# A change to a kernel

A Trainium2 kernel in raw Bass. Each change is traced through the code before it is run; then its result is given, and at the end why.

## The inputs

From the reference program:

~~~python
kernel_name = 'mk_audio_tower_d1_tok_audfeat768_r4_b19ad9'
~~~

The reference program's inputs, by name, type and shape:

~~~text
x: float32 [32, 125, 192]
L0_tok_w: float32 [192, 1]
L0_tok_b: float32 [1]
L0_attn_w_qkv: float32 [576, 192]
L0_attn_b_qkv: float32 [576]
L0_attn_w_proj: float32 [192, 192]
L0_attn_b_proj: float32 [192]
L0_attn_sw_qkv: float32 [576]
L0_attn_sw_proj: float32 [192]
L0_attn_s_a1: float32 [1]
L0_attn_s_attn: float32 [1]
L0_attn_s_a2: float32 [1]
L0_attn_s_a3: float32 [1]
L0_ffn_scale: float32 [192]
L0_ffn_gate_w: float32 [16, 192]
L0_ffn_gate_b: float32 [16]
L0_ffn_w1: float32 [16, 192, 384]
L0_ffn_b1: float32 [16, 384]
L0_ffn_w2: float32 [16, 192, 192]
L0_ffn_b2: float32 [16, 192]
~~~

## The kernel

This version passes the check below. Parts that the changes do not touch are left out, as marked.

~~~python
from contextlib import ExitStack
import numpy as np
import concourse.bass as bass
from concourse import mybir
ALU = mybir.AluOpType
ACT = mybir.ActivationFunctionType
AX = mybir.AxisListType.X
F32 = mybir.dt.float32
F16 = mybir.dt.float16
BF16 = mybir.dt.bfloat16
I8 = mybir.dt.int8
I16 = mybir.dt.int16
I32 = mybir.dt.int32
U16 = mybir.dt.uint16
B, N, C = 32, 125, 192
KEEP = 88
H, DH = 12, 16
E, FF = 16, 192
T = B * KEEP
TT = T // 128
NQ = B // 4
NT = 3 * NQ
MAIN = 96
TAIL = 32
HC = 3
CA, CB = 128, C - 128
XS = 16.0
WS = 64.0
LN_EPS = 1e-5
C0 = 0.35815147
TINY = 2.0 ** -60
# ... lines 32 to 34 left out
def audio_tower(nc, x, tok_w, tok_b, w_qkv, b_qkv, w_proj, b_proj, sw_qkv, sw_proj, s_a1, s_attn,
                s_a2, s_a3, ffn_scale, gate_w, gate_b, w1, b1, w2, b2, out):
    ctx = ExitStack()
    with ctx:
# ... lines 39 to 61 left out
        xT = carve([3, 4 * MAIN], F16, 2)
        qk8 = carve([6, 384], I8, 1)
# ... lines 64 to 66 left out
        vacc = carve([2, C], F32, 4)
# ... lines 68 to 74 left out
        fwT = sb("fwT", [MAIN, T], F16)
        gws = sb("gws", [128, 4, E], F16)
        stage = sb("stage", [128, 2, 1536], F32)
        S_u = sb("S_u", [128, H, KEEP], I8)
        S_w = sb("S_w", [128, H, KEEP], U16)
# ... lines 80 to 82 left out
        S_sq = sb("S_sq", [128, H, KEEP], F32)
        S_e = sb("S_e", [128, H, KEEP], F32)
# ... lines 85 to 90 left out
        pTs = sb("pTs", [128, H, 128], BF16)
# ... lines 92 to 99 left out
        idf = sb("idf", [128, 128], F32)
        idh = sb("idh", [128, 128], F16)
        idb = sb("idb", [128, 128], BF16)
        ones = sb("ones", [128, 128], F32)
        lower = sb("lower", [N, N], F32)
        iota = sb("iota", [N, MAIN], F32)
        score = sb("score", [N, B], F32)
        scoreb = sb("scoreb", [N, B], F32)
        rank = sb("rank", [N, B], F32)
        sc = sb("sc", [128, 8], F32)
        inv = sb("inv", [128, 4], F32)
        kf = sb("kf", [128, 24], F32)
        ki = sb("ki", [128, 4], I32)
        one_row = sb("one_row", [128, 1], F32)
        one_ws = sb("one_ws", [128, 1], F32)
        qkA = sb("qkA", [128, 6], F32)
        qkB = sb("qkB", [128, 6], F32)
        sw_n = sb("sw_n", [MAIN, 8], F32)
        isw_n = sb("isw_n", [MAIN, 8], F32)
        vA = sb("vA", [128, C], F32)
        vB = sb("vB", [128, C], F32)
        pA = sb("pA", [128, C], F32)
        pB = sb("pB", [128, C], F32)
# ... lines 123 to 125 left out
        mv2 = sb("mv2", [128, NT, 2], F32)
        rs = sb("rs", [128, 6, NT], F32)
        b2s = sb("b2s", [MAIN, C], F16)
# ... lines 129 to 138 stand in the diff
        pick = [buf[0:N, :, :].rearrange("p a b -> p (a b)").bitcast(F32)[:, 0:4 * MAIN].rearrange("p (b n) -> p b n", b=4)
                for buf in (S_pow, S_p)]
        used[0] = 0
# ... lines 142 to 145 left out
        aw = [carve([2, 2 * FF], F16, 2) for _ in range(2)]
        aT = [carve([2, 384], F16, 2) for _ in range(2)]
# ... lines 148 to 164 left out
        fwide = S_sq[:, :, :].rearrange("p a b -> p (a b)")[:, 0:TT * 48].bitcast(F16).rearrange("p (t r) -> p t r", t=TT)
        extra = sb("extra", [128, 3 * E + C], F32)
        stb = sb("stb", [128, NT, 6], F32)
        pS = pb("pS", [128, 4, 512], F32)
        pP = pb("pP", [128, 2, 1024], BF16)
        pO = pb("pO", [128, 512], F32)
        pX = pb("pX", [128, 512], F32)
        proj_ps = pP[:, 1, 512:896].bitcast(F32)
        s_all = pS[:, :, 0:HC * KEEP]
        u_all = S_u[:, :, :].rearrange("p (j c) m -> p j (c m)", j=4)
# ... lines 175 to 183 stand in the diff
        hid_ps = [pS[:, 0:2, 0:2 * FF], pS[:, 2:4, 0:2 * FF]]
        aT_ps = [b[:, 0:384].bitcast(F16).rearrange("p (e n) -> p e n", e=2) for b in (pX, pO)]
        sum_ps = [pP[:, i, :].bitcast(F32)[:, 0:C] for i in range(2)]
        names = """tok_loaded small_loaded pads_zeroed nat_loaded nat8 nat_wide zeroed wt_ps wt_done consts
            iota_ready masks_ready
            scored score_ready diag_ready bcast tied ranked picked gathered evac_x stat_a stat_b var1 root1 rstd1
            norm1 high1 low1 pool_steps xT_tail xr_filled xr_drained qk_cast v_8 v_cast
            scores_ready u_ready max_ready w_ready g_ready rho_ready pow_ready sq_ready e_ready
            sum_ready sum1_ready ln_ready y_ready ratio_ready rb_ready p_ready pT_ready pTs_ready o_ready
            o8_ready oq_ready proj_ready pr_a pr_b resid stats2
# ... lines 194 to 201 left out
        stage_loaded = [sem(f"stage_loaded{i}") for i in range(2)]
# ... lines 203 to 205 left out
        K_UQ, K_X, K_IX, K_GB, K_C, K_NB2, K_KK, K_CO, K_TINY, K_LNE = range(10)
        def k(col):
            return kf[:, col:col + 1]
# ... lines 209 to 310 left out
        def _(pool):
            pool.memset(qkA[:, :], 0.0).then_inc(s["pads_zeroed"], 1)
            pool.memset(qkB[:, :], 0.0).then_inc(s["pads_zeroed"], 1)
            pool.memset(extra[:, :], 0.0).then_inc(s["extra_zero"], 1)
            for t in (idf, idh, idb):
# ... lines 316 to 319 left out
            for t in (idf, idh, idb):
                pool.affine_select(out=t[:, :], in_=t[:, :], compare_op=ALU.not_equal, fill=1.0, base=0,
                                   pattern=[[-1, 128]], channel_multiplier=1).then_inc(s["masks_ready"], 1)
            pool.affine_select(out=lower[:, :], in_=lower[:, :], compare_op=ALU.is_gt, fill=0.0, base=0,
                               pattern=[[-1, N]], channel_multiplier=1).then_inc(s["masks_ready"], 1)
            pool.iota(iota[:, :], [[1, MAIN]], base=0, channel_multiplier=0,
# ... lines 326 to 338 stand in the diff
                                                    (gws[0:CB, 3, :], extra[0:CB, E:2 * E], gws[0:CB, 2, :]),
                                                    (gws[96:128, 3, :], extra[96:128, 2 * E:3 * E], gws[96:128, 3, :]),
                                                    (b2s[64:MAIN, :], extra[64:MAIN, 3 * E:], b2s[64:MAIN, :]))):
                    pool.wait_ge(s["extra_low"], done)
                    pool.tensor_tensor(dst, a, b, ALU.subtract).then_inc(s["extra_low"], 1)
            def low_expert(m, e, r, half):
                st, done = stage_in[r][:, half, :], m * 10 + 5 * half
                pool.wait_ge(s["stage_high"], m * 3 + 3)
                for k_, (rows, kind, ws, at, width) in enumerate(((slice(0, 128), 0, w1s, 0, 384), (slice(0, CB), 2, w1s, 384, 384),
                                                                  (slice(96, 128), 3, w1s, 1152, 384), (slice(0, 128), 0, w2s, 768, C),
                                                                  (slice(0, CB), 2, w2s, 960, C))):
                    if k_ or half:
# ... lines 351 to 370 stand in the diff
                low_halves(pool, xw, xn, s["low1"])
            def settled():
                pool.sem_inc(s["pool_steps"], 1)
            def cast_qk(q, r):
                for c in range(2 * HC):
                    pool.wait_ge(s["xr_drained"], 11 * q + (4 + c))
                    settled()
                    pool.tensor_copy((qT, kT)[c // HC][r][:, c % HC, :], qk8[:, c, :]).then_inc(s["qk_cast"], 1)
            def cast_v(q, r, h):
                pool.wait_ge(s["v_8"], 2 * q + (h + 1))
                settled()
                for b in range(2):
                    pool.tensor_copy(vq[r][:, 2 * h + b, :, 0:DH],
                                     v8[0:MAIN, 2 * h + b, :].rearrange("p (h d) -> p h d", d=DH)).then_inc(s["v_cast"], 1)
# ... lines 385 to 389 left out
            def slot(st, n, q):
                i, rn = st % 3, (st // 3 + 1) % 2
                if 2 <= st <= NT + 1:
                    pool.wait_ge(s["o8_ready"], n - 1)
                    if st >= 3:
# ... lines 395 to 411 stand in the diff
                    if i == 2:
                        cast_v(q + 1, rn, 0)
                        cast_v(q + 1, rn, 1)
                if i == 2 and st // 3 + 2 < NQ:
                    low_x(q + 2)
            tile_slots(pool, slot)
            for q in range(NQ):
# ... lines 419 to 422 left out
            pool.wait_ge(s["fw_high"], 2)
            pool.tensor_tensor(fwide[:, :, 32:32 + E], fw2[:, :, :], fwide[:, :, 0:E],
                               ALU.subtract).then_inc(s["fw_low"], 1)
# ... lines 426 to 441 stand in the diff
                               ACT.Copy).then_inc(s["stage_high"], 1)
                act.wait_ge(s["stage_scaled"], m + 1)
                act.activation(w2s[:, 0:4:2, bass.ds(e, 2), :].rearrange("p k e f -> p e k f"),
                               stage_in[r][:, :, 768:1152].rearrange("p e (k f) -> p e k f", k=2),
                               ACT.Copy).then_inc(s["stage_high"], 1)
            def high_w1(e, r):
# ... lines 448 to 478 stand in the diff
                act.activation(u_all, s_all, ACT.Identity, scale=k(K_UQ)).then_inc(s["u_ready"], 1)
# ... lines 480 to 486 stand in the diff
                i, nxt = st % 3, st // 3 + 1 < NQ
                if st < NT:
                    act.wait_ge(s["w_ready"], n + 1)
                    act.wait_ge(s["pow_ready"], n)
                    act.activation(S_g[:, :, :], S_w[:, :, :], ACT.Identity, scale=k(K_IX),
                                   bias=k(K_GB)).then_inc(s["g_ready"], 1)
                if nxt and i == 1:
                    quant_qk(q + 1, 0)
                if st < NT - 1:
                    quant_scores(n + 1)
                if nxt and i == 1:
                    quant_qk(q + 1, 1)
                if 2 <= st <= NT + 1:
                    act.wait_ge(s["o_ready"], n - 1)
# ... lines 501 to 510 stand in the diff
                        act.wait_ge(s["ratio_ready"], n)
                    act.activation(S_sq[:, :, :], S_rho[:, :, :], ACT.Square, bias=k(K_NB2)).then_inc(s["sq_ready"], 1)
                if nxt and i == 1:
                    quant_qk(q + 1, 2)
                if 1 <= st <= NT:
# ... lines 516 to 518 left out
                    act.activation(pTs[0:KEEP, 0:8, :].rearrange("p h n -> p (h n)"), pP[0:KEEP, 0, :],
                                   ACT.Copy).then_inc(s["pTs_ready"], 1)
                    act.wait_ge(s["pT_ready"], 2 * n)
                    act.activation(pTs[0:KEEP, 8:12, :].rearrange("p h n -> p (h n)"), pP[0:KEEP, 1, 0:512],
                                   ACT.Copy).then_inc(s["pTs_ready"], 1)
                if nxt and i == 1:
                    quant_qk(q + 1, 3)
                    quant_qk(q + 1, 4)
# ... lines 527 to 533 stand in the diff
                if nxt and i == 1:
                    quant_qk(q + 1, 5)
                if st < NT:
                    act.wait_ge(s["ln_ready"], n + 1)
                    act.activation(S_sq[:, :, :], S_sq[:, :, :], ACT.Exp, scale=-1.0).then_inc(s["y_ready"], 1)
# ... lines 539 to 543 left out
            for q in range(NQ):
# ... lines 545 to 547 left out
                act.activation(tw[:, :, 0:C], ts_[:, :, :], ACT.Copy).then_inc(s["high2"], 1)
# ... lines 549 to 552 left out
            for col in (0, 64):
                act.activation(fwide[:, :, col:col + E], fw2[:, :, :], ACT.Copy).then_inc(s["fw_high"], 1)
            for g in range(3):
                act.wait_ge(s["fwT_filled"], g + 1)
                m = min(8, TT - 8 * g)
                act.activation(fwT[:, 1024 * g:1024 * g + 128 * m], fwT_psum[g][:, 0:128 * m],
                               ACT.Copy).then_inc(s["fwT_ready"], 1)
            def pair(st, p, it):
# ... lines 561 to 571 left out
                if 2 <= st <= 8 * TT + 1:
# ... lines 573 to 575 left out
                    act.activation(aT[r], aT_ps[r], ACT.Copy).then_inc(s["aTs_ready"], 1)
            pair_slots(act, pair)
        @block.vector
        def _(dve):
            chain = [0]
            def link(ins):
                chain[0] += 1
                ins.then_inc(s["dve_chain"], 1)
                dve.wait_ge(s["dve_chain"], chain[0])
            dve.wait_ge(s["tok_loaded"], 16)
            for b in range(B):
# ... lines 587 to 590 left out
                dve.tensor_tensor_reduce(junk[b % 10], x_in[:, b, :], wtok[:, :], 1.0, 0.0, ALU.mult, ALU.add,
# ... lines 592 to 594 left out
            dve.tensor_scalar(scoreb[:, :], score[:, :], sc[0:N, 0:1], None, ALU.add).then_inc(s["score_ready"], 1)
            link(dve.reciprocal(inv[:, :], sc[:, 1:5]))
            link(dve.reciprocal(isw_n[:, :], sw_n[:, :]))
            dve.wait_ge(s["nat_loaded"], 32)
            for j in range(6):
# ... lines 600 to 641 stand in the diff
                    n = 3 * q + i
                    if n >= 3:
                        dve.wait_ge(s["stat_b"], n - 2)
                    dve.bn_stats(st6[:, i, :], xsel[:, n, :]).then_inc(s["stat_a"], 1)
                for i in range(3):
                    n = 3 * q + i
                    dve.wait_ge(s["stat_a"], n + 1)
                    dve.bn_aggr(mv[:, n, :], st6[:, i, :]).then_inc(s["stat_b"], 1)
            dve.wait_ge(s["masks_ready"], 5)
            for g in range(NQ):
                dve.wait_ge(s["bcast"], g + 1)
                for j in range(4):
                    b = 4 * g + j
                    if b >= 5:
                        dve.wait_ge(s["ranked"], b - 4)
                    dve.scalar_tensor_tensor(junk[b % 5][:, 0:N], bc_ps[g % 2][0:N, j, :], scoreb[:, b:b + 1],
                                             lower[:, :], ALU.is_equal, ALU.mult).then_inc(s["tied"], 1)
                for j in range(4):
                    b = 4 * g + j
                    dve.wait_ge(s["tied"], b + 1)
# ... lines 662 to 677 stand in the diff
            link(dve.reciprocal(rs[:, 2, :], rs[:, 1, :]))
            link(dve.tensor_scalar(rs[:, 3, :], rs[:, 2, :], XS, None, ALU.mult))
            def norm_x(q):
                for i in range(3):
                    if i == 0:
                        dve.wait_ge(s["low1"], 2 * q)
                    dve.tensor_scalar(xn[:, i, :], xsel[:, 3 * q + i, :], mv[:, 3 * q + i, 0:1],
                                      rs[:, 3, bass.ds(3 * q + i, 1)], ALU.subtract, ALU.mult).then_inc(s["norm1"], 1)
            def evac_xT(q, i):
# ... lines 687 to 696 stand in the diff
                if not first:
                    dve.wait_ge(s["v_cast"], 4 * q + (2 * h - 2))
                dve.tensor_tensor(v8[0:MAIN, 2 * h:2 * h + 2, :], vacc[0:MAIN],
                                  vB[0:MAIN, :].unsqueeze(1).broadcast_to([MAIN, 2, C]), ALU.add).then_inc(s["v_8"], 1)
            dve.wait_ge(s["gathered"], NQ)
            norm_x(0)
# ... lines 703 to 709 stand in the diff
                i, nxt = st % 3, st // 3 + 1 < NQ
                m = n - 3
                if st < NT:
# ... lines 713 to 718 left out
                    dve.scalar_tensor_tensor(S_w[:, :, :], S_u[:, :, :], k(K_C),
                                             negmx[:, :].unsqueeze(2).broadcast_to([128, H, KEEP]), ALU.add,
                                             ALU.add).then_inc(s["w_ready"], 1)
                if st >= 3:
                    dve.wait_ge(s["proj_ready"], n - 2)
                    dve.tensor_tensor(pr[:, :], proj_ps, pA[:, :], ALU.mult).then_inc(s["pr_a"], 1)
# ... lines 725 to 746 left out
                if st >= 3:
                    dve.wait_ge(s["pr_a"], n - 2)
                    dve.tensor_tensor(pr8[:, :], pr[:, :], pB[:, :], ALU.add).then_inc(s["pr_b"], 1)
                if st < NT:
                    dve.wait_ge(s["g_ready"], n + 1)
                    dve.wait_ge(s["sq_ready"], n)
                    dve.scalar_tensor_tensor(S_rho[:, :, :], S_g[:, :, :], k(K_X), S_w[:, :, :], ALU.mult,
                                             ALU.subtract).then_inc(s["rho_ready"], 1)
                    dve.wait_ge(s["e_ready"], n)
# ... lines 756 to 765 stand in the diff
                    dve.tensor_scalar(stg[:, :, 0:1152], stg[:, :, 0:1152], WS, None, ALU.mult).then_inc(s["stage_scaled"], 1)
                if nxt and i == 2:
                    quant_v(q + 1, 0, False)
                    scale_v(q + 1, 1)
                if st >= 3:
                    dve.wait_ge(s["pr_b"], n - 2)
                    dve.scalar_tensor_tensor(xsel[:, m, :], pr8[:, :], sc[:, 4:5], xsel[:, m, :], ALU.mult,
                                             ALU.add).then_inc(s["resid"], 1)
                if nxt and i == 2:
                    quant_v(q + 1, 1, False)
                if i == 2 and st // 3 + 2 < NQ:
# ... lines 777 to 780 left out
                if st < NT:
# ... lines 782 to 789 left out
                    dve.tensor_reduce(esum[:, :], S_e[:, :, :], AX, ALU.add).then_inc(s["sum_ready"], 1)
# ... lines 791 to 795 left out
            for n in range(NT):
                ins = dve.bn_aggr(mv2[:, n, :], stb[:, n, :])
# ... lines 798 to 851 left out
            for t in range(TT):
                ins = dve.max(best[:, t, :], gates[:, t, 0:E])
# ... lines 854 to 858 left out
            for t in range(TT):
                ins = dve.match_replace(out=marked[:, t, :], in_to_replace=keep4[:, t, :], in_values=gates[:, t, :],
# ... lines 861 to 879 left out
            def pair(st, p, it):
# ... lines 881 to 901 left out
                if st < 8 * TT:
                    if st >= 2:
                        dve.wait_ge(s["a_ready"], 2 * p - 2)
                    dve.tensor_scalar(lin[r], hid_ps[r][:, :, FF:2 * FF], -6.0 * XS * WS, 8.0 * XS * WS, ALU.max,
# ... lines 906 to 912 left out
            dve.wait_ge(s["fwT_ready"], 3)
            pair_slots(dve, pair)
            finish_tile(1, TT - 1, TT // 2 - 1)
# ... lines 916 to 932 stand in the diff
                    pe.wait_ge(s["evac_x"], g - 1)
                for i in range(3):
                    pe.matmul(xsel_ps[g % 2][0:MAIN, i, :], pick[g % 2][:, i, :], x_in[:, 4 * g + i, :],
                              start=True, stop=True)
# ... lines 937 to 943 stand in the diff
                    pe.wait_ge(s["ranked"], 4 * (g - 1))
# ... lines 945 to 953 stand in the diff
                pe.wait_ge(s["xr_drained"], 11 * q + i)
                src = xw[:, i, :]
# ... lines 956 to 974 stand in the diff
                pe.wait_ge(s["u_ready"], n)
                for c in range(HC):
                    for rows, at, m, b in ((slice(0, MAIN), MAIN * i, MAIN, i),
                                           (slice(MAIN, 128), 3 * MAIN + TAIL * i, TAIL, 3)):
                        for j in range(4):
                            blk = slice(32 * j, 32 * j + 32)
                            ins = pe.matmul(pS[rows, j, KEEP * c:KEEP * c + KEEP], qT[r][blk, c, at:at + m],
                                            kT[r][blk, c, MAIN * b:MAIN * b + KEEP], start=True, stop=True)
                ins.then_inc(s["scores_ready"], 1)
            pe.wait_ge(s["low1"], 2)
# ... lines 985 to 993 stand in the diff
                if nxt and i == 1:
                    project_qk(q + 1, 0)
                if nxt and i == 2:
                    project_v(q + 1, 0)
# ... lines 998 to 1000 left out
                if nxt and i == 0:
                    pe.wait_ge(s["low1"], 2 * (q + 1) + 2)
# ... lines 1003 to 1007 left out
                if 1 <= st <= NT:
# ... lines 1009 to 1011 left out
                    for h in range(8):
                        ins = pe.transpose(pP[0:KEEP, 0, 128 * h:128 * h + 128], S_p[:, h, :].bitcast(BF16), idb[:, :])
                    ins.then_inc(s["pT_ready"], 1)
                    if st >= 3:
                        pe.wait_ge(s["pr_a"], n - 2)
                    for h in range(8, 12):
                        ins = pe.transpose(pP[0:KEEP, 1, 128 * (h - 8):128 * (h - 8) + 128], S_p[:, h, :].bitcast(BF16),
# ... lines 1019 to 1026 left out
                if 2 <= st <= NT + 1:
# ... lines 1028 to 1031 left out
                    for c in range(HC):
                        ins = pe.matmul(proj_ps, oq[:, 128 * c:128 * c + 128], WpT[:, c, :],
                                        start=c == 0, stop=c == HC - 1)
                    ins.then_inc(s["proj_ready"], 1)
                if 1 <= st <= NT:
# ... lines 1037 to 1042 left out
                    for c in range(HC):
                        for j in range(4):
                            for b, lo, hi in ((ip, 0, MAIN), (3, MAIN, 128)):
                                ins = pe.matmul(pO[32 * j:32 * j + 32, 128 * c + lo:128 * c + hi],
# ... lines 1047 to 1055 left out
            for q in range(NQ):
                pe.wait_ge(s["low2"], 2 * q + 2)
                for i in range(3):
# ... lines 1059 to 1061 left out
                    src, dst = tw[:, i, :], tT_ps[n % 2]
# ... lines 1063 to 1069 left out
            for t in range(TT):
                cols = slice(128 * t, 128 * t + 128)
                for n, (lhs, kind) in enumerate(((tT[:, 0, cols], 0), (tT[:, 0, cols], 1), (tT[:, 1, cols], 0),
                                                 (tT[:, 2, cols], 2), (tE[:, cols], 3))):
                    ins = pe.matmul(gate_psum[:, t, :], lhs, gws[:, kind, :], start=n == 0, stop=n == 4)
            ins.then_inc(s["gate_filled"], 1)
            pe.wait_ge(s["fw_low"], 1)
            for t in range(TT):
                ins = pe.transpose(fwT_psum[t // 8][:, 128 * (t % 8):128 * (t % 8) + 128], fwide[:, t, :], idh[:, :])
# ... lines 1079 to 1082 left out
            def pair(st, p, it):
                r = st % 2
                if st < 8 * TT:
# ... lines 1086 to 1089 left out
                    for e in range(2):
                        ee = 2 * (st % 8) + e
                        for n, (lhs, kind) in enumerate(((tT[:, 0, bass.ts(t, 128)], 0), (tT[:, 0, bass.ts(t, 128)], 1),
                                                         (tT[:, 1, bass.ts(t, 128)], 0), (tT[:, 2, bass.ts(t, 128)], 2),
                                                         (tE[:, bass.ts(t, 128)], 3))):
                            ins = pe.matmul(hid_ps[r][:, e, :], lhs, w1s[:, kind, ee, :], start=n == 0, stop=n == 4)
                    ins.then_inc(s["h_ready"], 1)
                if 2 <= st <= 8 * TT + 1:
# ... lines 1098 to 1101 left out
                    for e in range(2):
                        src = aw[r][:, e, :]
                        dst = aT_ps[r][:, e, :].rearrange("p (k n) -> p k n", k=3)
                        pe.transpose(dst[:, 0, :], src[:, 0:CA], idh[:, :])
                        pe.transpose(dst[:, 1, :], src[:, 256:384], idh[:, :])
                        ins = pe.transpose(dst[:, 2, :], src[:, CA:CA + 128], idh[:, :])
                    ins.then_inc(s["aT_filled"], 1)
                if st >= 3:
# ... lines 1110 to 1116 left out
                    for e in range(2):
                        ee = 2 * (pst % 8) + e
                        src = aT[1 - r][:, e, :].rearrange("p (k n) -> p k n", k=3)
                        last = pst % 8 == 7 and e == 1
                        for n, (lhs, kind, rows) in enumerate(((0, 0, 128), (0, 1, 128), (1, 0, 128), (2, 2, 128),
                                                               (2, 3, CB))):
                            ins = pe.matmul(sum_ps[tpar], src[0:rows, lhs, :], w2s[0:rows, kind, ee, :], start=False,
# ... lines 1124 to 1148 left out
~~~

## The check

Each version is built for the chip and then run in the instruction-level simulator with its race detector on. The run must end, and the outputs must be finite and agree with the reference within bounds. A version can fail by a data race, a semaphore race, a deadlock, NaN or inf, wrong values, a read of memory that it has not written, or a refusal by the build. The simulator fills memory that was never written with NaN and refuses most reads of bytes that still belong to an earlier tile.

## Change 1, to the kernel above

~~~diff
--- before.py
+++ after.py
@@ -129,10 +129,10 @@
         stage_in = [stage, tT[:, :, :].rearrange("p a b -> p (a b)").bitcast(F32)[:, 0:3072].rearrange("p (e x) -> p e x", e=2)]
         w_nat = tE[0:MAIN, :].bitcast(F32)[:, 0:6 * C].rearrange("p (j c) -> p j c", j=6)
         wp_nat = fwT[:, :].bitcast(F32)[:, 0:2 * C].rearrange("p (j c) -> p j c", j=2)
-        w_i8 = S_sq[0:MAIN, :, :].rearrange("p a b -> p (a b)")[:, 0:6 * C // 4].bitcast(I8).rearrange("p (j c) -> p j c", j=6)
-        wp_i8 = S_sq[0:MAIN, :, :].rearrange("p a b -> p (a b)")[:, 300:300 + 2 * C // 4].bitcast(I8).rearrange("p (j c) -> p j c", j=2)
-        w_wide = S_e[0:MAIN, :, :].rearrange("p a b -> p (a b)")[:, 0:6 * 128].bitcast(F16).rearrange("p (j c) -> p j c", j=6)
-        wp_wide = pTs[0:MAIN, :, :].rearrange("p a b -> p (a b)")[:, 0:768].rearrange("p (j h d) -> p j h d", j=2, h=H)
+        w_i8 = fwT[:, :].bitcast(I8)[:, 1536:1536 + 6 * C].rearrange("p (j c) -> p j c", j=6)
+        wp_i8 = fwT[:, :].bitcast(I8)[:, 2688:2688 + 2 * C].rearrange("p (j c) -> p j c", j=2)
+        w_wide = pTs[0:MAIN, :, :].rearrange("p a b -> p (a b)").bitcast(F16).rearrange("p (j c) -> p j c", j=6)
+        wp_wide = S_w[0:MAIN, :, :].rearrange("p a b -> p (a b)").bitcast(BF16)[:, 0:768].rearrange("p (j h d) -> p j h d", j=2, h=H)
         junk = [buf[0:N, :, :].rearrange("p a b -> p (a b)")[:, C * i:C * i + C] for buf in (S_sq, S_e) for i in range(5)]
         diag = [buf[0:N, :, :].rearrange("p a b -> p (a b)").bitcast(F32)[:, 0:4 * N].rearrange("p (b n) -> p b n", b=4)
                 for buf in (S_g, S_rho, S_rb, S_ratio)]
@@ -175,9 +175,11 @@
         xsel_ps = [pS[:, 2 * i:2 * i + 2, :].rearrange("p b (t c) -> p (b t) c", t=2)[:, 0:3, 0:C] for i in range(2)]
         bc_ps = [pO[:, 0:4 * N].rearrange("p (b n) -> p b n", b=4), pX[:, 0:4 * N].rearrange("p (b n) -> p b n", b=4)]
         wT_ps = [pP[:, i, :].bitcast(F16) for i in range(2)]
-        wpT_ps = pO[:, :].bitcast(BF16)[:, 0:HC * C].rearrange("p (c n) -> p c n", c=HC)
+        wpT_ps = pS[:, 3, :].bitcast(BF16)[:, 0:HC * C].rearrange("p (c n) -> p c n", c=HC)
         xT_ps = pX[:, 0:C].bitcast(F16).rearrange("p (k n) -> p k n", k=3)
         v_ps = pX[0:MAIN, 0:2 * C].rearrange("p (b c) -> p b c", b=2)
+        first_ps = [pX] + [pS[:, j, :] for j in range(4)] + [pO]
+        v_first = [bank[0:MAIN, 0:2 * C].rearrange("p (b c) -> p b c", b=2) for bank in (pX, pS[:, 0, :])]
         tT_ps = [b[:, 0:C].bitcast(F16).rearrange("p (k n) -> p k n", k=3) for b in (pX, pO)]
         gate_psum = pP[:, 0, :].bitcast(F32)[:, 0:TT * E].rearrange("p (t e) -> p t e", t=TT)
         fwT_psum = [pS[:, i, :].bitcast(F16)[0:MAIN, :] for i in range(3)]
@@ -326,13 +328,6 @@
                       allow_small_or_imprecise_dtypes=True).then_inc(s["masks_ready"], 1)
             for t in (WA, WD, stage[:, :, 1152:1536], stage_in[1][:, :, 1152:1536], vq[0], vq[1], wp_wide):
                 pool.memset(t[tuple([slice(None)] * len(t.shape))], 0.0).then_inc(s["zeroed"], 1)
-            pool.wait_ge(s["zeroed"], 7)
-            pool.wait_ge(s["nat8"], 8)
-            pool.tensor_copy(w_wide[:, :, 0:C], w_i8).then_inc(s["nat_wide"], 1)
-            pool.tensor_copy(w_wide[:, :, C:256], w_i8[:, :, CA:C]).then_inc(s["nat_wide"], 1)
-            for j in range(2):
-                pool.tensor_copy(wp_wide[:, j, :, 0:DH],
-                                 wp_i8[:, j, :].rearrange("p (h d) -> p h d", d=DH)).then_inc(s["nat_wide"], 1)
             def low_extra():
                 pool.wait_ge(s["extra_high"], 4)
                 for done, (dst, a, b) in enumerate(((gws[:, 1, :], extra[:, 0:E], gws[:, 0, :]),
@@ -351,20 +346,33 @@
                         pool.wait_ge(s["stage_low"], done + k_)
                     pool.tensor_tensor(ws[rows, min(kind + 1, 3), e, :], st[rows, at:at + width],
                                        ws[rows, kind, e, :], ALU.subtract).then_inc(s["stage_low"], 1)
+            def pick_tokens(g):
+                if g >= 2:
+                    pool.wait_ge(s["gathered"], g - 1)
+                for j in range(4):
+                    b = 4 * g + j
+                    pool.wait_ge(s["ranked"], b + 1)
+                    pool.tensor_scalar(pick[g % 2][:, j, :], iota[:, :], rank[:, b:b + 1], None,
+                                       ALU.is_equal).then_inc(s["picked"], 1)
+            pool.wait_ge(s["zeroed"], 7)
+            pool.wait_ge(s["masks_ready"], 5)
             pool.wait_ge(s["score_ready"], 1)
-            for g in range(NQ):
-                if g >= 4:
-                    pool.wait_ge(s["bcast"], g - 3)
-                pool.tensor_tensor(diag[g % 4], idf[0:N, 0:N].unsqueeze(1).broadcast_to([N, 4, N]),
-                                   scoreb[:, 4 * g:4 * g + 4].unsqueeze(2).broadcast_to([N, 4, N]),
-                                   ALU.mult).then_inc(s["diag_ready"], 1)
-                if g == 3:
+            for g in range(NQ + 3):
+                if g < NQ:
+                    if g >= 4:
+                        pool.wait_ge(s["bcast"], g - 3)
+                    pool.tensor_tensor(diag[g % 4], idf[0:N, 0:N].unsqueeze(1).broadcast_to([N, 4, N]),
+                                       scoreb[:, 4 * g:4 * g + 4].unsqueeze(2).broadcast_to([N, 4, N]),
+                                       ALU.mult).then_inc(s["diag_ready"], 1)
+                if g >= 3:
+                    pick_tokens(g - 3)
+                if g == 4:
                     low_extra()
                     pool.wait_ge(s["extra_low"], 4)
-                if g >= 4:
-                    low_expert((g - 4) // 2, g - 4, (g - 4) // 2 % 2, g % 2)
-            for e in range(4, 8):
-                low_expert(e // 2, e, e // 2 % 2, e % 2)
+                if g >= 5 and g % 2:
+                    e = (g - 5) // 2
+                    low_expert(e // 2, e, e // 2, e % 2)
+            low_expert(1, 3, 1, 1)
             def low_x(q):
                 pool.wait_ge(s["norm1"], 3 * q + 3)
                 pool.wait_ge(s["high1"], q + 1)
@@ -395,17 +403,17 @@
                         pool.wait_ge(s["proj_ready"], n - 2)
                     settled()
                     pool.tensor_copy(oq[:, :], o8[:, :]).then_inc(s["oq_ready"], 1)
-                if st == 0:
+                if st == 21:
                     pool.wait_ge(s["nat8"], 8)
-                    pool.wait_ge(s["low1"], 4)
+                    pool.wait_ge(s["oq_ready"], n - 1)
                     pool.memset(tE[64:128, :], 0.0).then_inc(s["te_ones"], 1)
                     for m, p in enumerate((64, 96)):
                         pool.wait_ge(s["te_ones"], m + 1)
                         pool.memset(tE[p:p + 1, :], XS).then_inc(s["te_ones"], 1)
                     pool.wait_ge(s["te_ones"], 3)
-                if i == 0 and 3 <= st <= 12:
+                if i == 0 and st <= 15:
                     for half in range(2):
-                        low_expert(q + 3, q * 2 + (6 + half), (st // 3 + 3) % 2, half)
+                        low_expert(q + 2, q * 2 + (4 + half), st // 3 % 2, half)
                 if st // 3 + 1 < NQ:
                     if i == 1:
                         cast_qk(q + 1, rn)
@@ -426,16 +434,23 @@
         @block.scalar
         def _(act):
             act.wait_ge(s["zeroed"], 7)
+            act.wait_ge(s["nat8"], 8)
+            act.activation(w_wide[:, :, 0:C], w_i8, ACT.Copy).then_inc(s["nat_wide"], 1)
+            act.activation(w_wide[:, :, C:256], w_i8[:, :, CA:C], ACT.Copy).then_inc(s["nat_wide"], 1)
+            for j in range(2):
+                act.activation(wp_wide[:, j, :, 0:DH], wp_i8[:, j, :].rearrange("p (h d) -> p h d", d=DH),
+                               ACT.Copy).then_inc(s["nat_wide"], 1)
             act.wait_ge(s["wt_ps"], 3)
             for dst, src in ((WA, wT_ps[0]), (WD, wT_ps[1])):
                 act.activation(dst[:, 0:768].rearrange("p (g d) -> p g d", d=32)[:, :, 0:DH],
                                src[:, 0:2 * C].rearrange("p (g d) -> p g d", d=DH), ACT.Copy).then_inc(s["wt_done"], 1)
                 act.activation(dst[:, 768:768 + C], src[:, 2 * C:3 * C], ACT.Copy).then_inc(s["wt_done"], 1)
             act.activation(WpT[:, :, :], wpT_ps, ACT.Copy).then_inc(s["wt_done"], 1)
-            act.wait_ge(s["extra_scaled"], 1)
-            for dst, src in ((gws[:, 0, :], extra[:, 0:E]), (gws[:, 2, :], extra[:, E:2 * E]),
-                             (gws[64:128, 3, :], extra[64:128, 2 * E:3 * E]), (b2s[:, :], extra[0:MAIN, 3 * E:])):
-                act.activation(dst, src, ACT.Copy).then_inc(s["extra_high"], 1)
+            def high_extra():
+                act.wait_ge(s["extra_scaled"], 1)
+                for dst, src in ((gws[:, 0, :], extra[:, 0:E]), (gws[:, 2, :], extra[:, E:2 * E]),
+                                 (gws[64:128, 3, :], extra[64:128, 2 * E:3 * E]), (b2s[:, :], extra[0:MAIN, 3 * E:])):
+                    act.activation(dst, src, ACT.Copy).then_inc(s["extra_high"], 1)
             def high_bias(m, e, r):
                 act.wait_ge(s["bias_scaled"], m + 1)
                 act.activation(w1s[64:128, 3, bass.ds(e, 2), :], stage_in[r][64:128, :, 1152:1536],
@@ -448,31 +463,33 @@
                 act.activation(w1s[:, 0:4:2, bass.ds(e, 2), :].rearrange("p k e f -> p e k f"),
                                stage_in[r][:, :, 0:768].rearrange("p e (k f) -> p e k f", k=2),
                                ACT.Copy).then_inc(s["stage_high"], 1)
-            act.wait_ge(s["consts"], 1)
             for q in range(NQ):
                 act.wait_ge(s["gathered"], q + 1)
                 act.activation(xsel[:, 3 * q:3 * q + 3, :], xsel_ps[q % 2], ACT.Copy).then_inc(s["evac_x"], 1)
-                if q % 2 == 0:
-                    m, r = q // 2, q // 2 % 2
-                    st = stage_in[r]
-                    act.wait_ge(stage_loaded[r], 128 * (m // 2 + 1))
+                if q == 0:
+                    high_extra()
+                if q in (1, 4):
+                    m = q // 3
+                    st = stage_in[m]
+                    act.wait_ge(s["consts"], 1)
+                    act.wait_ge(stage_loaded[m], 128)
                     act.activation(st[64:128, :, 1152:1344], st[64:128, :, 1152:1344], ACT.Copy, scale=WS)
                     act.activation(st[64:128, :, 1344:1536], st[64:128, :, 1344:1536], ACT.Identity, scale=WS,
                                    bias=one_ws[64:128, :]).then_inc(s["bias_scaled"], 1)
                     act.activation(st[:, :, 0:1152], st[:, :, 0:1152], ACT.Copy, scale=WS).then_inc(s["stage_scaled"], 1)
-                    high_bias(m, q, r)
-                else:
-                    high_w1(q - 1, q // 2 % 2)
+                if q in (2, 5):
+                    high_bias(q // 3, 2 * (q // 3), q // 3)
+                    high_w1(2 * (q // 3), q // 3)
             act.wait_ge(s["var1"], 1)
             act.activation(rs[:, 1, :], rs[:, 0, :], ACT.Sqrt).then_inc(s["root1"], 1)
             def high_x(q):
                 act.wait_ge(s["norm1"], 3 * q + 3)
                 act.activation(xw[:, :, 0:C], xn[:, :, :], ACT.Copy).then_inc(s["high1"], 1)
-            def quant_qk(q, c):
+            def quant_qk(q, c, bank=pX):
                 act.wait_ge(s["xr_filled"], 11 * q + (4 + c))
                 if c == 0:
                     act.wait_ge(s["qk_cast"], 6 * q)
-                act.activation(qk8[:, c, :], pX[:, 0:384], ACT.Identity, scale=qkA[:, c:c + 1],
+                act.activation(qk8[:, c, :], bank[:, 0:384], ACT.Identity, scale=qkA[:, c:c + 1],
                                bias=qkB[:, c:c + 1]).then_inc(s["xr_drained"], 1)
             def quant_scores(n):
                 act.wait_ge(s["scores_ready"], n + 1)
@@ -480,7 +497,7 @@
             act.wait_ge(s["consts"], 1)
             high_x(0)
             for c in range(6):
-                quant_qk(0, c)
+                quant_qk(0, c, first_ps[c])
             high_x(1)
             quant_scores(0)
             def slot(st, n, q):
@@ -501,10 +518,9 @@
                     if st >= 3:
                         act.wait_ge(s["oq_ready"], n - 2)
                     act.activation(o8[:, :], pO[:, 0:384], ACT.Identity, scale=k(K_CO)).then_inc(s["o8_ready"], 1)
-                late = i == 0 and 3 <= st <= 12
+                late, r = i == 0 and st <= 15, st // 3 % 2
                 if late:
-                    r = (st // 3 + 3) % 2
-                    high_bias(q + 3, q * 2 + 6, r)
+                    high_bias(q + 2, q * 2 + 4, r)
                 if st < NT:
                     act.wait_ge(s["rho_ready"], n + 1)
                     if st >= 1:
@@ -527,7 +543,7 @@
                 if i == 2 and st // 3 + 2 < NQ:
                     high_x(q + 2)
                 if late:
-                    high_w1(q * 2 + 6, r)
+                    high_w1(q * 2 + 4, r)
                 if st < NT:
                     act.wait_ge(s["e_ready"], n + 1)
                     act.activation(S_sq[:, :, :], S_e[:, :, :], ACT.Ln, bias=k(K_TINY)).then_inc(s["ln_ready"], 1)
@@ -600,42 +616,43 @@
                 dve.tensor_scalar(w_i8[:, j, :], w_nat[:, j, :], isw_n[:, j:j + 1], None, ALU.mult).then_inc(s["nat8"], 1)
             for j in range(2):
                 dve.tensor_scalar(wp_i8[:, j, :], wp_nat[:, j, :], isw_n[:, 6 + j:7 + j], None, ALU.mult).then_inc(s["nat8"], 1)
-            t0, t1, t2 = kf[:, 10:13], kf[:, 13:16], kf[:, 16:19]
-            ia = inv[:, 1:2]
-            link(dve.tensor_scalar(kf[:, 10:11], ia, 0.6931, None, ALU.mult))
-            link(dve.tensor_scalar(kf[:, 11:12], ia, 0.96963238 / C0, None, ALU.mult))
-            link(dve.tensor_scalar(kf[:, 12:13], ia, ia, 1.0 / C0, ALU.mult, ALU.mult) if False else
-                 dve.scalar_tensor_tensor(kf[:, 12:13], ia, 1.0 / C0, ia, ALU.mult, ALU.mult))
-            link(dve.tensor_copy(ki[:, 0:3], t0))
-            link(dve.tensor_copy(t1, ki[:, 0:3]))
-            link(dve.tensor_tensor(t2, t1, t0, ALU.is_gt))
-            link(dve.tensor_tensor(t1, t1, t2, ALU.subtract))
-            link(dve.tensor_tensor(kf[:, 16:17], kf[:, 13:14], kf[:, 10:11], ALU.is_lt))
-            link(dve.tensor_tensor(k(K_X), kf[:, 13:14], kf[:, 16:17], ALU.add))
-            link(dve.reciprocal(k(K_IX), k(K_X)))
-            link(dve.tensor_scalar(k(K_GB), k(K_IX), -0.5, 0.5, ALU.mult, ALU.add))
-            link(dve.tensor_scalar(k(K_C), k(K_X), 30.0, None, ALU.mult))
-            link(dve.tensor_scalar(k(K_NB2), kf[:, 14:15], -0.5, None, ALU.mult))
-            link(dve.tensor_tensor(kf[:, 17:18], k(K_NB2), k(K_NB2), ALU.mult))
-            link(dve.tensor_tensor(k(K_KK), kf[:, 15:16], kf[:, 17:18], ALU.subtract))
-            link(dve.scalar_tensor_tensor(kf[:, 18:19], sc[:, 1:2], DH ** -0.5, sc[:, 1:2], ALU.mult, ALU.mult))
-            link(dve.tensor_tensor(k(K_UQ), kf[:, 18:19], ia, ALU.mult))
-            link(dve.tensor_scalar(kf[:, 19:20], sc[:, 1:2], 2.0 ** 111, None, ALU.mult))
-            link(dve.tensor_tensor(k(K_CO), kf[:, 19:20], inv[:, 2:3], ALU.mult))
-            link(dve.memset(k(K_TINY), TINY))
-            link(dve.memset(one_row[:, :], 0.0))
-            for p in (64, 96):
-                link(dve.memset(one_row[p:p + 1, :], 1.0))
-            link(dve.tensor_scalar(one_ws[:, :], one_row[:, :], WS, None, ALU.mult))
-            link(dve.tensor_scalar(qkA[:, :], qkA[:, :], inv[:, 0:1], 1.0 / XS, ALU.mult, ALU.mult))
-            link(dve.tensor_scalar(qkB[:, :], qkB[:, :], inv[:, 0:1], None, ALU.mult))
-            link(dve.tensor_scalar(vA[:, :], vA[:, :], inv[:, 0:1], 1.0 / XS, ALU.mult, ALU.mult))
-            link(dve.tensor_scalar(vB[:, :], vB[:, :], inv[:, 0:1], None, ALU.mult))
-            link(dve.tensor_scalar(pA[:, :], pA[:, :], sc[:, 3:4], inv[:, 3:4], ALU.mult, ALU.mult))
-            link(dve.tensor_scalar(pB[:, :], pB[:, :], inv[:, 3:4], None, ALU.mult))
-            dve.wait_ge(s["extra_loaded"], 16 * 8)
-            dve.tensor_scalar(extra[:, :], extra[:, :], WS, None, ALU.mult).then_inc(s["extra_scaled"], 1)
-            dve.engine_nop().then_inc(s["consts"], 1) if False else dve.memset(kf[:, 20:21], 0.0).then_inc(s["consts"], 1)
+            def constants():
+                t0, t1, t2 = kf[:, 10:13], kf[:, 13:16], kf[:, 16:19]
+                ia = inv[:, 1:2]
+                link(dve.tensor_scalar(kf[:, 10:11], ia, 0.6931, None, ALU.mult))
+                link(dve.tensor_scalar(kf[:, 11:12], ia, 0.96963238 / C0, None, ALU.mult))
+                link(dve.tensor_scalar(kf[:, 12:13], ia, ia, 1.0 / C0, ALU.mult, ALU.mult) if False else
+                     dve.scalar_tensor_tensor(kf[:, 12:13], ia, 1.0 / C0, ia, ALU.mult, ALU.mult))
+                link(dve.tensor_copy(ki[:, 0:3], t0))
+                link(dve.tensor_copy(t1, ki[:, 0:3]))
+                link(dve.tensor_tensor(t2, t1, t0, ALU.is_gt))
+                link(dve.tensor_tensor(t1, t1, t2, ALU.subtract))
+                link(dve.tensor_tensor(kf[:, 16:17], kf[:, 13:14], kf[:, 10:11], ALU.is_lt))
+                link(dve.tensor_tensor(k(K_X), kf[:, 13:14], kf[:, 16:17], ALU.add))
+                link(dve.reciprocal(k(K_IX), k(K_X)))
+                link(dve.tensor_scalar(k(K_GB), k(K_IX), -0.5, 0.5, ALU.mult, ALU.add))
+                link(dve.tensor_scalar(k(K_C), k(K_X), 30.0, None, ALU.mult))
+                link(dve.tensor_scalar(k(K_NB2), kf[:, 14:15], -0.5, None, ALU.mult))
+                link(dve.tensor_tensor(kf[:, 17:18], k(K_NB2), k(K_NB2), ALU.mult))
+                link(dve.tensor_tensor(k(K_KK), kf[:, 15:16], kf[:, 17:18], ALU.subtract))
+                link(dve.scalar_tensor_tensor(kf[:, 18:19], sc[:, 1:2], DH ** -0.5, sc[:, 1:2], ALU.mult, ALU.mult))
+                link(dve.tensor_tensor(k(K_UQ), kf[:, 18:19], ia, ALU.mult))
+                link(dve.tensor_scalar(kf[:, 19:20], sc[:, 1:2], 2.0 ** 111, None, ALU.mult))
+                link(dve.tensor_tensor(k(K_CO), kf[:, 19:20], inv[:, 2:3], ALU.mult))
+                link(dve.memset(k(K_TINY), TINY))
+                link(dve.memset(one_row[:, :], 0.0))
+                for p in (64, 96):
+                    link(dve.memset(one_row[p:p + 1, :], 1.0))
+                link(dve.tensor_scalar(one_ws[:, :], one_row[:, :], WS, None, ALU.mult))
+                link(dve.tensor_scalar(qkA[:, :], qkA[:, :], inv[:, 0:1], 1.0 / XS, ALU.mult, ALU.mult))
+                link(dve.tensor_scalar(qkB[:, :], qkB[:, :], inv[:, 0:1], None, ALU.mult))
+                link(dve.tensor_scalar(vA[:, :], vA[:, :], inv[:, 0:1], 1.0 / XS, ALU.mult, ALU.mult))
+                link(dve.tensor_scalar(vB[:, :], vB[:, :], inv[:, 0:1], None, ALU.mult))
+                link(dve.tensor_scalar(pA[:, :], pA[:, :], sc[:, 3:4], inv[:, 3:4], ALU.mult, ALU.mult))
+                link(dve.tensor_scalar(pB[:, :], pB[:, :], inv[:, 3:4], None, ALU.mult))
+                dve.wait_ge(s["extra_loaded"], 16 * 8)
+                dve.tensor_scalar(extra[:, :], extra[:, :], WS, None, ALU.mult).then_inc(s["extra_scaled"], 1)
+                dve.memset(kf[:, 20:21], 0.0).then_inc(s["consts"], 1)
             def stats_x(q):
                 dve.wait_ge(s["evac_x"], q + 1)
                 for i in range(3):
@@ -662,16 +679,12 @@
                     dve.scalar_tensor_tensor(junk[5 + b % 5][:, 0:N], bc_ps[g % 2][0:N, j, :], scoreb[:, b:b + 1],
                                              junk[b % 5][:, 0:N], ALU.is_gt, ALU.add,
                                              accum_out=rank[:, b:b + 1]).then_inc(s["ranked"], 1)
-                if g >= 2:
-                    dve.wait_ge(s["gathered"], g - 1)
-                for j in range(4):
-                    b = 4 * g + j
-                    dve.wait_ge(s["ranked"], b + 1)
-                    dve.tensor_scalar(pick[g % 2][:, j, :], iota[:, :], rank[:, b:b + 1], None,
-                                      ALU.is_equal).then_inc(s["picked"], 1)
-                if g >= 1:
-                    stats_x(g - 1)
-            stats_x(NQ - 1)
+                if g == 1:
+                    constants()
+                if g >= 4:
+                    stats_x(g - 4)
+            for q in range(NQ - 4, NQ):
+                stats_x(q)
             dve.wait_ge(s["stat_b"], NT)
             dve.tensor_scalar(rs[:, 0, :], mv[:, :, 1], LN_EPS, None, ALU.add).then_inc(s["var1"], 1)
             dve.wait_ge(s["root1"], 1)
@@ -687,10 +700,10 @@
                 dve.wait_ge(s["xr_filled"], 11 * q + (i + 1))
                 dve.tensor_copy(xT[:, :, 3 * MAIN + TAIL * i:3 * MAIN + TAIL * (i + 1)], xT_ps[:, :, MAIN:128]).then_inc(s["xT_tail"], 1)
                 dve.tensor_copy(xT[:, :, MAIN * i:MAIN * i + MAIN], xT_ps[:, :, 0:MAIN]).then_inc(s["xr_drained"], 1)
-            def scale_v(q, h):
+            def scale_v(q, h, bank=v_ps):
                 dve.wait_ge(s["xr_filled"], 11 * q + (10 + h))
                 dve.wait_ge(s["v_8"], 2 * q + h)
-                dve.tensor_tensor(vacc[0:MAIN], v_ps, vA[0:MAIN, :].unsqueeze(1).broadcast_to([MAIN, 2, C]),
+                dve.tensor_tensor(vacc[0:MAIN], bank, vA[0:MAIN, :].unsqueeze(1).broadcast_to([MAIN, 2, C]),
                                   ALU.mult).then_inc(s["xr_drained"], 1)
             def quant_v(q, h, first):
                 dve.wait_ge(s["xr_drained"], 11 * q + (10 + h))
@@ -703,7 +716,7 @@
             for i in range(3):
                 evac_xT(0, i)
             for h in range(2):
-                scale_v(0, h)
+                scale_v(0, h, v_first[h])
                 quant_v(0, h, True)
             norm_x(1)
             def slot(st, n, q):
@@ -756,10 +769,10 @@
                     dve.tensor_scalar(S_pow[:, :, :], S_g[:, :, :], 127.0, 128.0, ALU.add, ALU.mult).then_inc(s["pow_ready"], 1)
                 if nxt and i == 0:
                     evac_xT(q + 1, 2)
-                if i == 0 and 3 <= st <= 12:
-                    r = (st // 3 + 3) % 2
+                if i == 0 and st <= 15:
+                    r = st // 3 % 2
                     stg = stage_in[r]
-                    dve.wait_ge(stage_loaded[r], q * 64 + 64 * (5 - r))
+                    dve.wait_ge(stage_loaded[r], q * 64 + 64 * (4 - r))
                     dve.tensor_scalar(stg[64:128, :, 1152:1344], stg[64:128, :, 1152:1344], WS, None, ALU.mult)
                     dve.tensor_scalar(stg[64:128, :, 1344:1536], stg[64:128, :, 1344:1536], one_row[64:128, :], WS,
                                       ALU.add, ALU.mult).then_inc(s["bias_scaled"], 1)
@@ -916,17 +929,6 @@
         @block.tensor
         def _(pe):
             pe.wait_ge(s["masks_ready"], 5)
-            pe.wait_ge(s["nat_wide"], 4)
-            for kind in range(2):
-                for j in range(6):
-                    ins = pe.transpose(wT_ps[kind][:, MAIN * j:MAIN * j + MAIN],
-                                       w_wide[:, j, 128 * kind:128 * kind + 128], idh[0:MAIN, 0:MAIN])
-                ins.then_inc(s["wt_ps"], 1)
-            for c in range(HC):
-                for j in range(2):
-                    ins = pe.transpose(wpT_ps[:, c, MAIN * j:MAIN * j + MAIN],
-                                       wp_wide[:, j, 4 * c:4 * c + 4, :].rearrange("p h d -> p (h d)"), idb[0:MAIN, 0:MAIN])
-            ins.then_inc(s["wt_ps"], 1)
             def gather(g):
                 pe.wait_ge(s["picked"], 4 * g + 4)
                 if g >= 2:
@@ -937,7 +939,6 @@
                     ins = pe.matmul(xsel_ps[g % 2][MAIN:128, i, :], pick[g % 2][:, 3, TAIL * i:TAIL * i + TAIL],
                                     x_in[:, 4 * g + 3, :], start=True, stop=True)
                 ins.then_inc(s["gathered"], 1)
-            pe.wait_ge(s["wt_done"], 5)
             for g in range(NQ):
                 pe.wait_ge(s["diag_ready"], g + 1)
                 if g >= 2:
@@ -945,9 +946,24 @@
                 pe.matmul((pO, pX)[g % 2][:, 0:4 * N],
                           ones[0:N, :], diag[g % 4].rearrange("p b n -> p (b n)"),
                           start=True, stop=True).then_inc(s["bcast"], 1)
-                if g >= 1:
-                    gather(g - 1)
-            gather(NQ - 1)
+                if g == 1:
+                    pe.wait_ge(s["nat_wide"], 4)
+                    for kind in range(2):
+                        for j in range(6):
+                            ins = pe.transpose(wT_ps[kind][:, MAIN * j:MAIN * j + MAIN],
+                                               w_wide[:, j, 128 * kind:128 * kind + 128], idh[0:MAIN, 0:MAIN])
+                        ins.then_inc(s["wt_ps"], 1)
+                    for c in range(HC):
+                        for j in range(2):
+                            ins = pe.transpose(wpT_ps[:, c, MAIN * j:MAIN * j + MAIN],
+                                               wp_wide[:, j, 4 * c:4 * c + 4, :].rearrange("p h d -> p (h d)"), idb[0:MAIN, 0:MAIN])
+                    ins.then_inc(s["wt_ps"], 1)
+                if g >= 3:
+                    if g == 4:
+                        pe.wait_ge(s["wt_done"], 5)
+                    gather(g - 3)
+            for g in range(NQ - 3, NQ):
+                gather(g)
             pe.wait_ge(s["evac_x"], NQ)
             pe.wait_ge(s["ranked"], B)
             def transpose_x(q, i):
@@ -956,19 +972,19 @@
                 pe.transpose(xT_ps[:, 0, :], src[:, 0:CA], idh[:, :])
                 pe.transpose(xT_ps[:, 1, :], src[:, 256:384], idh[:, :])
                 pe.transpose(xT_ps[:, 2, :], src[:, CA:CA + 128], idh[:, :]).then_inc(s["xr_filled"], 1)
-            def project_qk(q, c):
-                pe.wait_ge(s["xr_drained"], 11 * q + (3 + c))
+            def project_qk(q, c, bank=pX):
+                pe.wait_ge(s["xr_drained"], 11 * q + (3 + c) if bank is pX else 3)
                 pe.wait_ge(s["xT_tail"], 3 * q + 3)
                 for kind, W in enumerate((WA, WA, WD)):
-                    ins = pe.matmul(pX[:, 0:384], W[:, 128 * c:128 * c + 128], xT[:, kind, :],
+                    ins = pe.matmul(bank[:, 0:384], W[:, 128 * c:128 * c + 128], xT[:, kind, :],
                                     start=kind == 0, stop=kind == 2)
                 ins.then_inc(s["xr_filled"], 1)
-            def project_v(q, h):
-                pe.wait_ge(s["xr_drained"], 11 * q + (9 + h))
+            def project_v(q, h, bank=v_ps):
+                pe.wait_ge(s["xr_drained"], 11 * q + (9 + h) if bank is v_ps else 5)
                 for b in range(2):
                     i = 2 * h + b
                     for kind, W in enumerate((WA, WA, WD)):
-                        ins = pe.matmul(v_ps[:, b, :], xT[:, kind, MAIN * i:MAIN * i + MAIN], W[:, 768:768 + C], start=kind == 0, stop=kind == 2)
+                        ins = pe.matmul(bank[:, b, :], xT[:, kind, MAIN * i:MAIN * i + MAIN], W[:, 768:768 + C], start=kind == 0, stop=kind == 2)
                 ins.then_inc(s["xr_filled"], 1)
             def scores(n, Q, i, r):
                 pe.wait_ge(s["qk_cast"], 6 * Q + 6)
@@ -985,9 +1001,11 @@
             for i in range(3):
                 transpose_x(0, i)
             for c in range(6):
-                project_qk(0, c)
-            for h in range(2):
-                project_v(0, h)
+                project_qk(0, c, first_ps[c])
+            pe.wait_ge(s["xr_drained"], 4)
+            project_v(0, 0, v_first[0])
+            project_v(0, 1, v_first[1])
+            pe.wait_ge(s["xr_drained"], 11)
             scores(0, 0, 0, 0)
             def slot(st, n, q):
                 i, nxt = st % 3, st // 3 + 1 < NQ
~~~

### Trace

1. Hunks in order.
 - Views: w_i8 and wp_i8 move to fwT bytes, w_wide to pTs, wp_wide to S_w.
 - PSUM: wpT_ps moves to pS bank 3; first_ps and v_first are new.
 - Pool: nat_wide copies removed; pick_tokens added; diag loop becomes 11 trips; low_expert re-spread; te_ones moves to st 21; late experts become q+2.
 - ACT: takes the nat_wide copies; high_extra, scaling and high_w1 are re-spread; quant_qk gets a bank.
 - DVE: constants() moves into g==1; picks removed; stats_x lags by 4; stage_loaded count changes; scale_v gets a bank.
 - PE: weight transposes move into g==1; gathers lag by 3; project_qk and project_v get banks and new xr_drained waits.

2. Do the new SBUF views overlap? fwT has 2816 F16, so 5632 bytes per partition. wp_nat takes 0–1536, w_i8 1536–2688, wp_i8 2688–3072: disjoint and inside. pTs has 1536 two-byte elements, exactly 6×256 for w_wide. S_w has 1056, and wp_wide needs 768. junk uses S_sq and S_e, diag uses S_g, S_rho, S_rb, S_ratio, pick uses S_pow and S_p; none touch pTs, S_w or fwT. w_wide is not zeroed, but columns 0:192 and 192:256 cover it. wp_wide is zeroed under `zeroed` 7, which ACT awaits. Sound.

3. Does wpT_ps in pS bank 3 meet the gathers? gather(0) uses banks 0 and 1 at g=3. gather(1) uses banks 2 and 3 at g=4, after `pe.wait_ge(s["wt_done"], 5)`. Closed by that line.

4. Can the prologue deadlock?
 - First trips: Pool does diag 0–2 freely, then diag 3 and pick(0) on ranked 1–4. PE does bcast 0 and 1, then needs nat_wide 4, which ACT gives after nat8 8; DVE did nat8 before its rank loop.
 - DVE runs groups 0 and 1, then constants(), which yields extra_scaled and consts.
 - Pool g=4 waits extra_high 4: ACT q=0 needs gathered 1, which PE gives at g=3 from picked 4.
 - Pool g=5 does diag 5, pick(2), then low_expert(0,0,0,0), needing stage_high 3 from ACT q=2, hence gathered 3. PE g=5 has diag_ready 6 and picked 12, both issued first.
 - Middle: DVE g=7 runs stats_x(3) on evac_x 4; gathered 4 comes from PE g=6.
 - Last: Pool g=9 needs stage_high 6 from ACT q=5, gathered 6, picked 24 from Pool g=8; g=10 pick(7) needs gathered 6. No cycle appears.

5. Are the stage indices right? The prologue handles m=0,1; slots st=0..15 with i==0 handle m=q+2=2..7. The DVE count is `q*64+64*(4-r)`: q=0 gives 256 (second load of buffer 0), q=1 gives 256, q=2 gives 384, q=5 gives 512. Buffer r=q%2 matches m%2. The DMA waits before reloads are left out and unchanged. Since the peeling of tile_slots is also unseen, nothing is concluded about it.

6. te_ones at st 21: oq_ready n-1=20 is Pool's own count after its copy in that slot; nat8 protects w_nat in tE. No fault is seen.

7. Does quantising the first group in separate banks keep PSUM safe? project_qk(0,c) uses pX, pS 0–3, pO, all waiting xr_drained 3. The prior readers are done under evac_x 8 and ranked 32. v_first[0] reuses pX after xr_drained 4, which is quant_qk(0,0); v_first[1] reuses pS bank 0 after 5, quant_qk(0,1). `bank is v_ps` is false for both, so both wait 5. scores waits 11 before writing pS. PSUM data order holds.

8. xr_drained has two incrementing engines: DVE in evac_xT and scale_v, ACT in quant_qk. Are its values still unambiguous? Formerly project_v(0,0) waited 9, so DVE's increment to 10 came after all six ACT increments. Now PE passes project_v(0,0) at 5, i.e. after quant_qk c=0,1. It then raises xr_filled to 10 (3 transposes + 6 qk + 1). DVE's scale_v(0,0) waits only `xr_filled` 10 and v_8 0, so it may increment xr_drained while ACT still owes c=2..5.

9. Who waits on values 6 to 9? Pool's cast_qk: `pool.wait_ge(s["xr_drained"], 11 * q + (4 + c))`, then reads `qk8[:, c, :]`. The call for q=0 is in left-out lines. It is nevertheless required: scores(0,0,0,0) waits qk_cast 6, and the slots cast only q+1. For c=2 the wait is 6: 3 evacs + 2 quants + scale_v(0,0) reach 6 without quant_qk(0,2). For c=5 the wait is 9, and 3+5+1 reaches it without quant_qk(0,5). Then Pool reads qk8 that ACT has not written.

10. Does anything else order them? ACT's quant_qk waits only xr_filled, with qk_cast 0 for c==0. Engines run independently and meet only at semaphores, as the overview page of the Trainium skill says. `settled()` only increments pool_steps after the wait. By ScalarE's rate, each 384-column drain takes about half a microsecond, so six v matmuls plus scale_v can well fit inside the four remaining drains. The overlap is realistic as well as possible.

11. Do the other waits survive? quant_v(0,0) waits 10: at that moment DVE has supplied 3+1, so all six of ACT's are required; sound. quant_v(0,1) and PE's 11 need everything. PE's 4 and its first 5 precede any scale_v, and its second 5 is already met. Only cast_qk's 6–9 are ambiguous.

12. Weighing: the views, banks, prologue order and counts close. The fault met first should be xr_drained in the first group, where ACT's and DVE's increments are no longer ordered and Pool's waits can be met by either. The forecast is a semaphore race; the unordered qk8 read is the data race behind it and ranks second.

Verdict before the run: it fails with a semaphore race (chance of passing: 7 in 100).

### Result

The version failed with a semaphore race.

~~~text
SemaphoreRace: DVE (I-2665) increments semaphore 132:xr_drained from 9 to 10 and is not ordered after Pool (I-447)'s wait for it >= 6, which can be met by Activation (I-1229) (incremented it to 6) and also by this update: on hardware the wait may pass after either.
~~~

## Trying a fix

Steps 8 and 9 found this: DVE (I-2665), likely `scale_v(0, 0)`, raises `xr_drained` beside ACT's six drains, so Pool's wait for 6, `cast_qk` with c=2, has two possible sources. The repair must order DVE's increment after all nine earlier ones, keeping the separate banks.

~~~diff
--- before.py
+++ after.py
@@ -717,4 +717,5 @@
                 evac_xT(0, i)
             for h in range(2):
+                dve.wait_ge(s["xr_drained"], 9 + h)
                 scale_v(0, h, v_first[h])
                 quant_v(0, h, True)
~~~

Three `evac_xT` and six `quant_qk` increments make exactly 9, so DVE's tenth comes after every increment that Pool's waits for 4 to 9 count. `scale_v(0, 1)` waits for 10, which `scale_v(0, 0)` gives. No cycle arises: the six `quant_qk` calls need only `xr_filled` up to 9, and PE issues those projections before the v ones. The remaining risk is a second fault in the left-out DMA waits or the peeling of `tile_slots`. Chance of passing: 85 in 100.

The patched version passed the check.

The pass confirms that the new wait orders `scale_v(0, 0)`'s increment; the patched version was not run on a chip. It cures the fault and keeps the separate banks and early v matmuls, but gives up any overlap of `scale_v(0, 0)` with ACT's last drains. "must order" is too strong: an increment ordered after Pool's waits would be safe too. A longer PE wait before `project_v` is another place, but would hold the matmuls back.

## Why change 1 failed

An increment that a `wait_ge` did not count is safe when it is ordered after that wait, or after the increments that the wait counted; one that is ordered after neither may stand in for one of them. The rule is the one the message applies.

Before the change `11 * q + (9 + h)` gave it on PE: the first `project_v` waited for 9, so `scale_v` followed all six ACT drains.

A chip could be harmed: Pool could copy `qk8[:, c, :]` before ACT writes it (not run).

The trace in hindsight. Steps 8 and 9 decided it, and their sums recount correctly.

Step 10's "about half a microsecond" is low. With two pointer operands, the Trainium skill's ScalarE page gives 186 + 2·93 + 0.833·384, about 692 ns, or about 599 ns back to back; the longer drains only widen the window. Step 10 also leaves out that PE issues the remaining `project_qk` calls before `project_v`, so fewer than four drains may be left by then. In the failing run the DVE increment came after all six ACT drains, so the overlap that step 10 calls realistic did not show there.

Step 9 inferred the q=0 `cast_qk` calls from left-out lines; the message's Pool wait bears them out. The `qk8` data race named as second goes with the same repair. The patched version's pass also shows no fault in the simulator from the moved views, banks, prologue order or stage counts.

To carry over. When a wait is lowered, moved or removed, list every engine whose increments it had ordered, and the semaphores they raise. For each remaining wait, check whether another engine's now earlier increment can stand in for the one it needs.
